# Ordering of PE and DVE around the last head's convolution, between the first batch's output tiles and the start of the feed-forward part

A Trainium2 kernel in raw Bass, reviewed for correctness before it was run.

## The reference

~~~python
import numpy as np
import jax
import jax.numpy as jnp
def _softmax(x, axis=-1):
    return jax.nn.softmax(x, axis=axis)
def _gelu(x):
    return jax.nn.gelu(x, approximate=True)
def _silu(x):
    return jax.nn.silu(x)
def _sigmoid(x):
    return jax.nn.sigmoid(x)
def _layernorm(x, axis=-1, eps=1e-05):
    m = jnp.mean(x, axis=axis, keepdims=True)
    v = jnp.var(x, axis=axis, keepdims=True)
    return (x - m) / jnp.sqrt(v + eps)
def _scatter_add(tgt, idx, src, axis=0):
    return tgt.at[idx].add(src)
def _segment_sum(src, seg, n):
    return jax.ops.segment_sum(src, seg, n)
kernel_name = 'mk_decoder_preln_d1_seqx_r4_133749'
def setup_inputs(seed: int=0):
    np.random.seed(seed)
    _w = jnp.asarray
    def _rec_inputs():
        import jax
        import jax.numpy as jnp
        _rk = jax.random.key(seed)
        x = 0.0003765 + 1 * jax.random.normal(jax.random.fold_in(_rk, 1), (8, 256, 512), jnp.float32)
        _lenS = 256 - jax.random.randint(jax.random.fold_in(_rk, 7), (8,), 0, max(1, 256 // 4) + 1, jnp.int32)
        _lenS2 = 256 - jax.random.randint(jax.random.fold_in(_rk, 8), (8,), 0, max(1, 256 // 4) + 1, jnp.int32)
        _ctx_2048P = jax.random.normal(jax.random.fold_in(_rk, 11), (8, 16, 512), jnp.float32)
        _ctx_2048c = jax.random.dirichlet(jax.random.fold_in(_rk, 511), 0.3 * jnp.ones((16,), jnp.float32), (8, 256))
        _ctx_2048t = jnp.einsum('bsk,bkd->bsd', _ctx_2048c, _ctx_2048P)
        _ctx_2048t = _ctx_2048t * jax.lax.rsqrt(jnp.mean(jnp.square(_ctx_2048t)) + 1e-12) * 0.953939
        ctx_2048 = -0.000292821 + 1.00034 * (_ctx_2048t + 0.3 * jax.random.normal(jax.random.fold_in(_rk, 611), (8, 256, 512), jnp.float32))
        return (x, ctx_2048)
    x, ctx_2048 = _rec_inputs()
    def _L0_attn_setup():
        import jax, jax.numpy as jnp
        import numpy as np
        import math
        N_HEADS = 32
        N_GROUPS = 8
        D_HEAD = 64
        D_MODEL = 512
        def _rope(x):
            S, D = (x.shape[-2], x.shape[-1])
            inv_freq = 1.0 / 10000.0 ** (jnp.arange(0, D, 2, dtype=jnp.float32) / D)
            freqs = jnp.arange(S, dtype=jnp.float32)[:, None] * inv_freq[None, :]
            cos = jnp.repeat(jnp.cos(freqs), 2, axis=-1)
            sin = jnp.repeat(jnp.sin(freqs), 2, axis=-1)
            x2 = x.reshape(*x.shape[:-1], D // 2, 2)
            rot = jnp.stack([-x2[..., 1], x2[..., 0]], axis=-1).reshape(x.shape)
            return x * cos + rot * sin
        key = jax.random.key(seed)
        ks = jax.random.split(key, 6)
        hidden_states = jax.random.normal(ks[0], (2, 512, D_MODEL), dtype=jnp.float32)
        s = 0.02
        Wq = jax.random.normal(ks[1], (D_MODEL, N_HEADS * D_HEAD), dtype=jnp.float32) * s
        Wk = jax.random.normal(ks[2], (D_MODEL, N_GROUPS * D_HEAD), dtype=jnp.float32) * s
        Wv = jax.random.normal(ks[3], (D_MODEL, N_GROUPS * D_HEAD), dtype=jnp.float32) * s
        Wo = jax.random.normal(ks[4], (N_HEADS * D_HEAD, D_MODEL), dtype=jnp.float32) * s
        bo = jnp.zeros((D_MODEL,), dtype=jnp.float32)
        return {'hidden_states': hidden_states, 'Wq': Wq, 'Wk': Wk, 'Wv': Wv, 'Wo': Wo, 'bo': bo}
    _L0_attn_all = _L0_attn_setup()
    _L0_attn_in = {k: v for k, v in _L0_attn_all.items() if k in ('Wq', 'Wk', 'Wv', 'Wo', 'bo')}
    del _L0_attn_all
    def _L0_xattn_setup():
        import jax, jax.numpy as jnp
        import numpy as np
        key = jax.random.key(seed)
        k1, k2, k3, k4, k5 = jax.random.split(key, 5)
        B, D_MODEL, L = (2, 256, 512)
        HEAD_DIM = 8
        H = D_MODEL // HEAD_DIM
        return {'k': jax.random.normal(k1, (B, D_MODEL, L), dtype=jnp.float32), 'v': jax.random.normal(k2, (B, D_MODEL, L), dtype=jnp.float32), 'q': jax.random.normal(k3, (B, D_MODEL, L), dtype=jnp.float32), 'ssm_kernel': jax.random.normal(k4, (H, L), dtype=jnp.float32), 'D': jax.random.normal(k5, (H,), dtype=jnp.float32), 'head_dim': HEAD_DIM}
    _L0_xattn_all = _L0_xattn_setup()
    _L0_xattn_in = {k: v for k, v in _L0_xattn_all.items() if k in ('ssm_kernel', 'D')}
    del _L0_xattn_all
    def _L0_ffn_setup():
        import jax, jax.numpy as jnp
        import numpy as np
        GROUP_SIZE = 64
        def ternary_quant(w_fp32, g=GROUP_SIZE):
            w = w_fp32.astype(jnp.bfloat16)
            w_g = w.reshape(-1, g)
            scale = jnp.clip(jnp.mean(jnp.abs(w_g), axis=-1, keepdims=True), 1e-08, None)
            q = jnp.clip(jnp.round(w_g / scale), -1, 1)
            w_hat = (q * scale).reshape(w.shape)
            return w + jax.lax.stop_gradient(w_hat - w)
        def rms_norm(x):
            eps = jnp.finfo(x.dtype).eps.astype(jnp.float32)
            xf = x.astype(jnp.float32)
            inv = jax.lax.rsqrt(jnp.mean(xf * xf, axis=-1, keepdims=True) + eps)
            return (xf * inv).astype(x.dtype)
        key = jax.random.key(seed)
        k1, k2, k3 = jax.random.split(key, 3)
        B, S, D = (2, 512, 512)
        H = 4 * D
        x = jax.random.normal(k1, (B, S, D), dtype=jnp.float32).astype(jnp.bfloat16)
        w_gate_up = jax.random.normal(k2, (2 * H, D), dtype=jnp.float32) * 0.02
        w_proj = jax.random.normal(k3, (D, H), dtype=jnp.float32) * 0.02
        return {'x': x, 'w_gate_up': w_gate_up, 'w_proj': w_proj}
    _L0_ffn_all = _L0_ffn_setup()
    _L0_ffn_in = {k: v for k, v in _L0_ffn_all.items() if k in ('w_gate_up', 'w_proj')}
    del _L0_ffn_all
    return {'x': x, 'ctx_2048': ctx_2048, 'L0_attn_Wq': _L0_attn_in['Wq'], 'L0_attn_Wk': _L0_attn_in['Wk'], 'L0_attn_Wv': _L0_attn_in['Wv'], 'L0_attn_Wo': _L0_attn_in['Wo'], 'L0_attn_bo': _L0_attn_in['bo'], 'L0_xattn_ssm_kernel': _L0_xattn_in['ssm_kernel'], 'L0_xattn_D': _L0_xattn_in['D'], 'L0_ffn_w_gate_up': _L0_ffn_in['w_gate_up'], 'L0_ffn_w_proj': _L0_ffn_in['w_proj']}
def reference(x, ctx_2048, L0_attn_Wq, L0_attn_Wk, L0_attn_Wv, L0_attn_Wo, L0_attn_bo, L0_xattn_ssm_kernel, L0_xattn_D, L0_ffn_w_gate_up, L0_ffn_w_proj):
    import jax
    import jax.numpy as jnp
    def _L0_attn_ref(hidden_states, Wq, Wk, Wv, Wo, bo):
        import jax, jax.numpy as jnp
        import numpy as np
        import math
        N_HEADS = 32
        N_GROUPS = 8
        D_HEAD = 64
        D_MODEL = 512
        def _rope(x):
            S, D = (x.shape[-2], x.shape[-1])
            inv_freq = 1.0 / 10000.0 ** (jnp.arange(0, D, 2, dtype=jnp.float32) / D)
            freqs = jnp.arange(S, dtype=jnp.float32)[:, None] * inv_freq[None, :]
            cos = jnp.repeat(jnp.cos(freqs), 2, axis=-1)
            sin = jnp.repeat(jnp.sin(freqs), 2, axis=-1)
            x2 = x.reshape(*x.shape[:-1], D // 2, 2)
            rot = jnp.stack([-x2[..., 1], x2[..., 0]], axis=-1).reshape(x.shape)
            return x * cos + rot * sin
        N, S, _ = hidden_states.shape
        n_rep = N_HEADS // N_GROUPS
        q = (hidden_states @ Wq).reshape(N, S, N_HEADS, D_HEAD).transpose(0, 2, 1, 3)
        k = (hidden_states @ Wk).reshape(N, S, N_GROUPS, D_HEAD).transpose(0, 2, 1, 3)
        v = (hidden_states @ Wv).reshape(N, S, N_GROUPS, D_HEAD).transpose(0, 2, 1, 3)
        q = _rope(q)
        k = _rope(k)
        k = jnp.repeat(k, n_rep, axis=1)
        v = jnp.repeat(v, n_rep, axis=1)
        scores = jnp.einsum('bhsd,bhtd->bhst', q, k)
        slopes = 2.0 ** (-(jnp.arange(1, N_HEADS + 1, dtype=jnp.float32) * 8.0 / N_HEADS))
        pos = jnp.arange(S, dtype=jnp.float32)
        alibi = -jnp.abs(pos[:, None] - pos[None, :])[None] * slopes[:, None, None]
        scores = (scores + alibi[None]) / math.sqrt(D_HEAD)
        scores = 30.0 * jnp.tanh(scores / 30.0)
        causal = jnp.tril(jnp.ones((S, S), dtype=bool))
        scores = jnp.where(causal[None, None], scores, -jnp.inf)
        probs = jax.nn.softmax(scores, axis=-1)
        ctx = jnp.einsum('bhst,bhtd->bhsd', probs, v)
        ctx = ctx.transpose(0, 2, 1, 3).reshape(N, S, N_HEADS * D_HEAD)
        return ctx @ Wo + bo
    def _L0_xattn_ref(k, v, q, ssm_kernel, D, head_dim):
        import jax, jax.numpy as jnp
        import numpy as np
        B, HD, L = k.shape
        H = HD // head_dim
        fft_size = 2 * L
        k_ = k.reshape(B, H, head_dim, L)
        v_ = v.reshape(B, H, head_dim, L)
        q_ = q.reshape(B, H, head_dim, L)
        kv = jnp.einsum('bhil,bhjl->bijhl', k_, v_)
        kv_f = jnp.fft.rfft(kv, n=fft_size)
        kernel_f = jnp.fft.rfft(ssm_kernel, n=fft_size)
        y = jnp.fft.irfft(kv_f * kernel_f, n=fft_size)[..., :L]
        out = y + kv * D[None, None, None, :, None]
        out = jnp.einsum('bijhl,bhil->bjhl', out, q_)
        out = jnp.transpose(out, (0, 2, 1, 3)).reshape(B, H * head_dim, L)
        return out.astype(k.dtype)
    def _L0_ffn_ref(x, w_gate_up, w_proj):
        import jax, jax.numpy as jnp
        import numpy as np
        GROUP_SIZE = 64
        def ternary_quant(w_fp32, g=GROUP_SIZE):
            w = w_fp32.astype(jnp.bfloat16)
            w_g = w.reshape(-1, g)
            scale = jnp.clip(jnp.mean(jnp.abs(w_g), axis=-1, keepdims=True), 1e-08, None)
            q = jnp.clip(jnp.round(w_g / scale), -1, 1)
            w_hat = (q * scale).reshape(w.shape)
            return w + jax.lax.stop_gradient(w_hat - w)
        def rms_norm(x):
            eps = jnp.finfo(x.dtype).eps.astype(jnp.float32)
            xf = x.astype(jnp.float32)
            inv = jax.lax.rsqrt(jnp.mean(xf * xf, axis=-1, keepdims=True) + eps)
            return (xf * inv).astype(x.dtype)
        wq_gu = ternary_quant(w_gate_up)
        gu = jnp.einsum('bsd,hd->bsh', x, wq_gu)
        gate, up = jnp.split(gu, 2, axis=-1)
        h = jax.nn.silu(gate) * up
        hn = rms_norm(h)
        wq_p = ternary_quant(w_proj)
        return jnp.einsum('bsh,dh->bsd', hn, wq_p)
    x = x + _L0_attn_ref(_layernorm(x, axis=-1), L0_attn_Wq, L0_attn_Wk, L0_attn_Wv, L0_attn_Wo, L0_attn_bo)
    x = x + _L0_xattn_ref(ctx_2048, ctx_2048, _layernorm(x, axis=-1), L0_xattn_ssm_kernel, L0_xattn_D, 8)
    x = x + _L0_ffn_ref(_layernorm(x, axis=-1), L0_ffn_w_gate_up, L0_ffn_w_proj)
    return x
_drawn_inputs = setup_inputs
def setup_inputs(seed=0):
    import zlib
    import numpy as np
    out = dict(_drawn_inputs(seed))
    spreads = {'L0_attn_bo': (0.0, 0.1)}
    factors = {'L0_attn_Wq': 4.55, 'L0_attn_Wk': 4.544, 'L0_ffn_w_gate_up': 5.229, 'L0_ffn_w_proj': 5.222}
    for name, (base, spread) in spreads.items():
        noise = np.random.default_rng([zlib.crc32(name.encode()), seed]).standard_normal(out[name].shape)
        drawn = base * np.exp(spread * noise) if base else spread * noise
        out[name] = jnp.asarray(drawn.astype(out[name].dtype))
    for name, factor in factors.items():
        out[name] = (out[name] * factor).astype(out[name].dtype)
    return out
~~~

## The kernel before

This version failed with a data race:

~~~text
PsumBankConflict: PSUM bank conflict (core 0): PE WRITE(bank) and the earlier DVE READ(bank) both use PSUM bank 7, partitions 0-31, and nothing orders them: the earlier instruction is DVE instruction #1021 and engine PE is only synchronized with DVE instructions through #1017. Two engines may not access one 2048-byte PSUM bank within the same 32-partition quadrant at the same time, reads included and whether or not their bytes overlap (here partitions 0-127 on DVE and 0-127 on PE): the bank is one single-ported RAM per partition and the hardware does not arbitrate. On trn2 the NEFF runs to completion and NRT reports TRAINIUM_NC_ERROR_TYPE_PSUM_COLLISION (NRT_EXEC_COMPLETED_WITH_ERR, code 1004), a colliding read can return corrupted data and a colliding Activation or DVE write is mostly dropped; measured for every pairing of a PE write, an Activation read or write and a DVE read or write in one block, clean across quadrants and across banks. Order the two with a semaphore wait, or put them on different banks. (neuron-cc's scheduler fences such pairs, in a pass concourse does not run; Tile serializes the accesses to each PSUM bank.)
Prior Instruction I-6882 : DVE TensorTensor out=[dt.float32@prod_set+2108:[[4096, 128], [512, 4], [1, 4]]] in=[dt.float32@bank_set+2080:[[4096, 128], [512, 4], [1, 4]], dt.float32@qT_set+341:[[11264, 128], [2816, 4], [1, 4]]] op=AluOpType.mult 
[cut]
~~~

Parts that the change does not touch are left out, as marked.

~~~python
import itertools
from contextlib import ExitStack
import concourse.bass as bass
import numpy as np
from concourse import mybir
F32 = mybir.dt.float32
F16 = mybir.dt.float16
BF16 = mybir.dt.bfloat16
I32 = mybir.dt.int32
ALU = mybir.AluOpType
ACT = mybir.ActivationFunctionType
AX_X = mybir.AxisListType.X
AX_XY = mybir.AxisListType.XY
ABSMAX = bass.bass_isa.ReduceOp.absmax
P = 128
B, S, D = 8, 256, 512
TT = S // P
DB = D // P
NH, NG, DH = 32, 8, 64
REP = NH // NG
KV = NG * DH
HALF = DH // 2
K_UNITS = KV // (2 * P)
UNITS = K_UNITS + NG
LATE = 3
EARLY = UNITS - LATE
KEY_UNITS = {0: 0, 5: 1}
QUERY_UNITS = {n: g for g, n in enumerate(n for n in range(UNITS) if n not in KEY_UNITS)}
UNIT_OF_KEYS = {j: n for n, j in KEY_UNITS.items()}
UNIT_OF_QUERIES = {g: n for n, g in QUERY_UNITS.items()}
CB = NH * DH // P
CAUSAL = S + P
HM, HD = 32, 8
ND = HD // 2
NP = HD * ND + HD // 2
WRAP = HD + ND - 1
LB = D // P
HID = 4 * D
HB = HID // P
GROUP = 64
AHEAD = 4
WQT = (2 * HID * D + D * HID) // (P * 512) // B
GUT = 2 * HID // P // B
LN_EPS = 1e-5
RMS_EPS = float(np.finfo(np.float32).eps)
ACT_SCALE = 2.0 ** 8
W_TOP = 2.0 ** 13
QK_DOWN = 2.0 ** -16
V_DOWN = 2.0 ** -17
SQ = 32
Q_PIECES, O_PIECES = 4, 8
O_SHIFT = 2
RING = 3
BIAS_SCALE = 2.0 ** 8
BIAS_ROWS = 6
W_FLOOR = 2.0 ** -3
ROOT_BIAS = 2.0 ** 64
SCALES = 2 + Q_PIECES + 1
SCALE_STEPS = 5
CAP = 30.0
SLOPES = [float(np.float32(2.0) ** np.float32(-(h + 1) * 8.0 / NH)) for h in range(NH)]
def decoder_layer(nc, x, ctx_pairs, wq, wk, wv, wo, bo, kern, dcoef, w_gu, w_p, rope_cos, rope_sin, key_bias, query_bias,
                  ident, out):
    x2_d = nc.dram_tensor("x2_scratch", (B * S, D), F32).ap()
    halves_d = nc.dram_tensor("unit_halves", (UNITS, 4, HALF, REP, S), F16).ap()
    kpad_d = nc.dram_tensor("kernel_padded", (HM, P + D), F32).ap()
    guq_d = nc.dram_tensor("gate_up_ternary", (2 * HID, D), BF16).ap()
    pq_d = nc.dram_tensor("proj_ternary", (D, HID), BF16).ap()
# ... lines 69 to 75 left out
    with ExitStack() as stack:
        def sem(name):
            return stack.enter_context(nc.semaphore(name))
        def sb_in(where):
            return lambda name, shape, dt=F32: where.enter_context(nc.sbuf_tensor(name, shape, dt))
        sb = sb_in(stack)
        bank = stack.enter_context(nc.psum_tensor("bank", [P, 8, 512], F32))
# ... lines 83 to 188 left out
        CUT_SLOT = 2
        w_cut = sc[:, CUT_SLOT].bitcast(BF16).rearrange("p (t n) -> p t n", t=WQT)
        I_K, I_V, I_O = 0, 3, 6
        I_Q = (1, 2, 4, 5)
        TOP_AT = ((7, 0), (6, 0), (7, 2), (7, 3), (7, 0), (7, 1), (1, 0))
# ... lines 194 to 196 left out
        WEIGHTS = {
# ... lines 198 to 201 left out
        BY_ROWS = range(I_K + 1, I_O)
        WO_BY_MAX, WO_BY_ROWS = (0, 1, 3, 5), (2, 4, 6, 7)
# ... lines 204 to 284 left out
        first_staged = sem("first_staged")
        first_mixed = sem("first_mixed")
        staged = sem("staged")
        to_filled = sem("to_filled")
# ... lines 289 to 309 left out
        N_ROPE = 2
        QUANT_STORES = 16 * (1 + WQT - GUT)
        STEPS = NG + 2
        WO_AFTER = 5
        WO_SEEN = 4
# ... lines 315 to 317 left out
        TAIL_SUM_AT, TAIL_BOTH = 5, 3 * HB // 4
        PLACED_K, PLACED_Q = 16 * 3, 16 * 2
        QUANT_STEPS = 11
        THRESHOLDS, DIGITS = 4, 8
        TURN = 512
        GU_TURNS = 2 * HID // TURN
        TURNS = GU_TURNS + HID // TURN
        SC_BANKS, PV_BANKS, WO_BANKS = (0, 1, 2), (3, 6, 7), (4, 5)
        def unit_bank(n):
            return SC_BANKS[(n + 2) % 3] if n < EARLY else WO_BANKS[(n - EARLY) % 2]
        FIRST_BANKS = (2, 0, 1, 5, 6, 3, 4, 5, 4, 5)
        AHEAD_BANKS = (4, 5, 4)
        def pv_bank(g, o):
            return PV_BANKS[(2 * g + o) % 3]
        STORES = UNITS // 2
# ... lines 333 to 487 left out
        def _(pe):
# ... lines 489 to 598 left out
                        for i in range(TT):
                            turn(b + 1, i)
                left = range(STEPS - WO_AFTER, NG)
                for n in range(EARLY):
                    project(b + 1, n)
                    if n < len(left):
                        output(b, left[n])
            def turn_x2(n):
                pe.wait_ge(h2_done, n + 1)
                if n >= len(X2_BANKS):
                    pe.wait_ge(qT_free, n - len(X2_BANKS) + 1)
                for k in range(LB):
                    mm = pe.transpose(bank[:, x2_bank(n), k * P:(k + 1) * P], hbuf[:, n % (2 * TT), k * P:(k + 1) * P], ident_s[:])
                mm.then_inc(t2_filled, 1)
            def last_batch():
                b = B - 1
                for step in range(STEPS):
                    filler(b, step)
                    if step < NG:
                        scores(b, step)
                    if step >= 2:
                        values(b, step - 2, False)
                    if step == NG:
                        pe.wait_ge(tanh_done, NG * B)
                    for n in X2_AT[step] if step in X2_AT else ():
                        turn_x2(n)
                for g in range(STEPS - WO_AFTER, NG):
                    output(b, g)
                    for n in X2_AT[STEPS + g]:
                        turn_x2(n)
            def top(n):
                where, part = TOP_AT[n]
                square, ones = square_and_ones(n)
                if n in BY_ROWS:
                    pe.wait_ge(row_squared, n)
                    if n > I_Q[0]:
                        pe.wait_ge(wscale_step, SCALE_STEPS * (n - 1) + 1)
                else:
                    pe.wait_ge(squared, 1 if n == I_K else 2)
                if n == I_O:
                    pe.wait_ge(fills, 4)
                pe.matmul(bank[:, where, part * P:(part + 1) * P], ones, square, start=True, stop=True).then_inc(top_filled, 1)
            def first_batch():
                pe.wait_ge(ident_in, 16)
                for i in range(TT):
                    turn(0, i)
                pe.wait_ge(fills, 3)
                top(I_K)
                top(I_Q[0])
                pe.wait_ge(w_lo_done, I_K + 1)
                top(I_Q[1])
                project(0, 0, True)
                pe.wait_ge(w_lo_done, I_Q[0] + 1)
                project(0, 1, True)
                top(I_V)
                project(0, 2, True)
                pe.wait_ge(w_lo_done, I_Q[1] + 1)
                project(0, 3, True)
                top(I_Q[2])
                for n in range(4, 6):
                    project(0, n, True)
                scores(0, 0, True)
                top(I_Q[3])
                pe.wait_ge(w_lo_done, I_V + 1)
                project_values(0, 0, True)
                scores(0, 1, True)
                project_values(0, 1, True)
                pe.wait_ge(w_lo_done, I_Q[2] + 1)
                for n in range(6, 8):
                    project(0, n, True)
                for step in range(2, STEPS):
                    if step == 3:
                        pe.wait_ge(w_lo_done, I_Q[3] + 1)
                    if 3 <= step < 5:
                        project(0, step + 5, True)
                    if step < NG:
                        scores(0, step, True)
                    values(0, step - 2, True)
                    if step == NG + 1:
                        pe.wait_ge(tanh_done, NG)
                        top(I_O)
                    if 6 <= step < 6 + len(AHEAD_BANKS):
                        project(1, step - 6, to=AHEAD_BANKS[step - 6])
                    if step == 5:
                        pe.wait_ge(unit_turned, UNITS)
                        for i in range(TT):
                            turn(1, i, WO_BANKS[0])
                for n in range(len(AHEAD_BANKS), EARLY):
                    project(1, n)
                    if n == 3:
                        pe.wait_ge(unit_turned, UNITS + len(AHEAD_BANKS))
                    for g in range(2 * (n - 3), 2 * (n - 2)):
                        pe.wait_ge(wo_lo_done, g + 1)
                        output(0, g)
            first_batch()
            with pe.Fori(1, B - 1) as b:
                attend(b)
            last_batch()
            def convolve_some(n, batches, rows):
                p = n % 2
                for l in rows:
                    dst = bank[:, 4 * p + l, :].rearrange("p (b c) -> p b c", c=HD * HD)[:, batches, 0:NP]
                    for m in range(l + 1):
                        d = l - m
                        mm = pe.matmul(dst, toep[:, n, d * P:(d + 1) * P], kv[:, p, m * B + batches.start:m * B + batches.stop, :],
                                       start=(m == 0), stop=(m == l))
                return mm
            def convolve(h, n):
                pe.wait_ge(kv_ready, h + 1)
                convolve_some(n, slice(0, B), range(LB)).then_inc(y_filled, 1)
            pe.wait_ge(qT_free, X2_EARLY)
            pe.wait_ge(pv_free, 2 * NG * B)
            convolve(0, 0)
            for n in range(X2_EARLY, B * TT):
                turn_x2(n)
            pe.wait_ge(qT_free, TT * B)
            pe.wait_ge(wo_undone, TT * B)
            convolve(1, 1)
            for h in range(2, AHEAD):
                pe.wait_ge(y_free, h - 1)
                convolve(h, h)
            with pe.Fori(1, HM // AHEAD - 1) as q:
                for n in range(AHEAD):
                    pe.wait_ge(y_free, AHEAD * q + n - 1)
                    convolve(AHEAD * q + n, n)
            for n in range(AHEAD - 1):
                pe.wait_ge(y_free, HM - AHEAD + n - 1)
                convolve(HM - AHEAD + n, n)
            def turn_out_tile(i, to):
                for k in range(LB):
                    mm = pe.transpose(bank[:, to + i, k * P:(k + 1) * P], stage[:, k, i * P:(i + 1) * P], ident_s[:])
                mm.then_inc(to_filled, 1)
            def turn_out(b):
                pe.wait_ge(staged, b + 1)
                for i in range(TT):
                    turn_out_tile(i, OUT)
            def turn_h3(b, to=OUT):
                for i in range(TT):
                    pe.wait_ge(h3_done, TT * b + i + 1)
                    for k in range(DB):
                        mm = pe.transpose(bank[:, to + i, k * P:(k + 1) * P], hbuf[:, i, k * P:(k + 1) * P], ident_s[:])
                    mm.then_inc(t3_filled, 1)
            def up(b, p, n, guarded):
                if n == 0:
                    pe.wait_ge(h3_lo_done, TT * (b + 1))
                if guarded:
                    pe.wait_ge(hid_done, HB // 2 * b + n - 1)
                for half in range(2):
                    for t in range(2):
                        dst = bank[:, 2 * half + n % 2, t * S:(t + 1) * S]
                        col = half * HID + (2 * n + t) * P
                        for k in range(DB):
                            pe.matmul(dst, guT[:, k, col:col + P], h3_hi[p][:, k, :], start=(k == 0), stop=False)
                            mm = pe.matmul(dst, guT[:, k, col:col + P], h3_lo[p][:, k, :], start=False, stop=(k == DB - 1))
                mm.then_inc(up_filled, 1)
            def sum_squares(b, p, tail=False):
                pe.wait_ge(sqsum_done, HB // 2 * (b + 1))
                if not tail:
                    pe.wait_ge(y_done, TT * b)
                for t in range(2):
                    mm = pe.matmul(bank[:, 0 if tail else 4, 0:S], ones[:], sqsum[:, p, t * S:(t + 1) * S], start=(t == 0), stop=(t == 1))
                mm.then_inc(sum_filled, 1)
            def down(b, last=False, tail=False):
                hi, lo, to = (tail_hi, tail_lo, 6) if tail else (hn_hi, hn_lo, 4)
                for c in range(HB):
                    if c == TURN3_AT and not (last or tail):
                        turn_h3(b + 2)
                    if c == TAIL_SUM_AT and last:
                        sum_squares(b + 1, 1, tail=True)
                    if c % 4 == 0:
                        pe.wait_ge(hn_lo_done, 4 * b + c // 4 + 1)
                    for i in range(TT) if not tail or c < TAIL_BOTH else ():
                        pe.matmul(bank[:, to + i, :], hi[:, c, i * P:(i + 1) * P], pT[:, c, :], start=(c == 0), stop=False)
                        mm = pe.matmul(bank[:, to + i, :], lo[:, c, i * P:(i + 1) * P], pT[:, c, :], start=False,
                                       stop=(c == HB - 1))
                        if c == HB - 1:
                            mm.then_inc(down_filled, 1)
                for i in range(TT) if tail else ():
                    for c in range(TAIL_BOTH, HB):
                        pe.matmul(bank[:, to + i, :], hi[:, c, i * P:(i + 1) * P], pT[:, c, :], start=False, stop=False)
                        mm = pe.matmul(bank[:, to + i, :], lo[:, c, i * P:(i + 1) * P], pT[:, c, :], start=False,
                                       stop=(c == HB - 1))
                    mm.then_inc(down_filled, 1)
            def ffn(b, p, first=False, last=False):
                for n in range(HB // 2):
                    up(b, p, n, not first or n >= 2)
                    if n == 1 and not first:
                        sum_squares(b - 1, 1 - p)
                    if n == (FIRST_OUT_AT if first else OUT_AT) and not last:
                        turn_out(b + 1)
                    if first and n == FIRST_TURN3_AT:
                        turn_h3(b + 1)
                if not first:
                    down(b - 1, last)
            pe.wait_ge(y_free, HM - 2)
            pe.wait_ge(kv_ready, HM)
            convolve_some(AHEAD - 1, slice(0, 1), range(LB)).then_inc(y_first_filled, 1)
            pe.wait_ge(y_free, HM - 1)
            pe.wait_ge(first_staged, 1)
            turn_out_tile(0, FIRST_OUT)
            convolve_some(AHEAD - 1, slice(1, B), (3, 2))
            pe.wait_ge(staged, 1)
            turn_out_tile(1, FIRST_OUT)
            convolve_some(AHEAD - 1, slice(1, B), (1, 0)).then_inc(y_filled, 1)
            turn_h3(0, FIRST_TURN3)
            pe.wait_ge(tern_in, 16 * TURNS)
            ffn(0, 0, first=True)
            pe.wait_ge(ones_done, 1)
            ffn(1, 1)
            with pe.Fori(1, B // 2 - 1) as i:
                ffn(2 * i, 0)
                ffn(2 * i + 1, 1)
            ffn(B - 2, 0)
            ffn(B - 1, 1, last=True)
            down(B - 1, tail=True)
        @block.scalar
        def _(act):
            def high(b, i, at=0):
                act.wait_ge(t_filled, TT * b + i + 1)
                act.activation(hT_hi[:, :, i * P:(i + 1) * P], bank[:, at + i, :].rearrange("p (k s) -> p k s", k=DB),
                               ACT.Copy, scale=ACT_SCALE).then_inc(hT_hi_done, 1)
            def take_values(b, i):
                act.wait_ge(v_filled, TT * b + i + 1)
                act.activation(v1[:, i, :, 0:DH], bank[:, WO_BANKS[i], :].rearrange("p (g c) -> p g c", g=NG),
                               ACT.Copy, scale=V_DOWN).then_inc(v_ready, 1)
            def high_weight(n):
                raw, hi, _ = WEIGHTS[n]
                act.wait_ge(wscale_step, SCALE_STEPS * (n + 1))
                act.activation(hi, raw, ACT.Copy, scale=wscale[:, n:n + 1]).then_inc(w_hi_done, 1)
            def sum_wo_rows(c):
                act.wait_ge(wo_in[c], 16)
                n = WO_BY_ROWS.index(c)
                if n:
                    act.wait_ge(wo_row_summed, n)
                act.activation(wo_hi[0], wo_raw[c], ACT.Square, accum_out=wmax_row[:, n:n + 1]).then_inc(wo_row_summed, 1)
            def square_wo_maxima():
                act.wait_ge(wpiece_done, len(WO_BY_MAX))
                act.activation(wmax_row[:, len(WO_BY_ROWS):O_PIECES], wmax_piece[:], ACT.Square).then_inc(wo_row_summed, 1)
            def high_wo(c):
                if c == 0:
                    act.wait_ge(wscale_step, SCALE_STEPS * (I_O + 1))
                    act.wait_ge(wo_in[0], 16)
                if c >= O_SHIFT:
                    act.wait_ge(wo_lo_done, c - O_SHIFT + 1)
                act.activation(wo_hi[c], wo_raw[c], ACT.Copy, scale=wscale[:, I_O:I_O + 1]).then_inc(wo_hi_done, 1)
            def take_sums(b, g, first):
                for o in range(2):
                    act.wait_ge(pv_filled, 2 * (NG * b + g) + o + 1)
                    if o == 0 and (g or not first):
                        act.wait_ge(rsum_turned, NG * b + g)
                    last = act.copy(rsum[o * DH:(o + 1) * DH], bank[DH:P, pv_bank(g, o), :])
                last.then_inc(sums_copied, 1)
            def high_ctx(b, g, first):
                act.wait_ge(pv_free, 2 * (NG * b + g) + 2)
                if g == 0 and not first:
                    act.wait_ge(wo_filled, TT * b)
                act.activation(ctx_hi[:, 2 * g:2 * g + 2, :], ctx32[:, g % 2], ACT.Copy).then_inc(ctx_hi_done, 1)
            def high_unit(b, n, first=False):
                act.wait_ge(unit_summed, UNITS * b + n + 1)
                if n >= 2 or not first:
                    act.wait_ge(unit_stored[n % 2], 16 * (STORES * b + n // 2))
                act.copy(halves[:, n % 2, 0], parts[:, n % RING, 0]).then_inc(unit_hi_done, 1)
            def round_share(f):
                act.wait_ge(wffn_in, 32 * (f + 1))
                act.copy(w_bf[:], wffn[:]).then_inc(w_rounded, 1)
            def spread(f, what, dst, step, part):
                rows = slice(part * (WQT // 2), (part + 1) * (WQT // 2))
                act.wait_ge(quant_step, QUANT_STEPS * f + step)
                act.copy(dst[:, rows].rearrange("p t (n c) -> p t n c", c=GROUP),
                         what[:, rows].unsqueeze(3).to_broadcast([P, WQT // 2, 512 // GROUP, GROUP])
                         ).then_inc(spread_done, 1)
            def soften(b, g):
                s = sc[:, g % 3]
                act.wait_ge(sc_filled, NG * b + g + 1)
                act.activation(s.rearrange("p (n c) -> p n c", n=3), bank[:, 0:3, :], ACT.Tanh,
                               scale=cap_scale[:, g // 2:g // 2 + 1]).then_inc(tanh_done, 1)
                act.wait_ge(tanh_done, NG * b + g + 1)
                act.activation(s, s, ACT.Exp, scale=CAP).then_inc(exp_done, 1)
            def attend(b):
                for step in range(STEPS):
                    if step == CUT_SLOT:
                        act.wait_ge(quant_step, QUANT_STEPS * (b - 1) + DIGITS)
                    if step < NG:
                        soften(b, step)
                    if step < TT:
                        take_values(b, step)
                    if step >= 2:
                        take_sums(b, step - 2, False)
                    if step == NG:
                        for i in range(TT):
                            high(b + 1, i)
                    if step >= 3:
                        high_ctx(b, step - 3, False)
                    if 2 <= step < 2 + LATE:
                        high_unit(b, EARLY + step - 2)
                    if step == NG:
                        round_share(b)
                high_ctx(b, NG - 1, False)
                for n in range(EARLY):
                    high_unit(b + 1, n)
                    if 1 <= n < 3:
                        spread(b, gthr, w_cut, THRESHOLDS, n - 1)
                    elif 3 <= n < 5:
                        spread(b, gscale, w_by, THRESHOLDS, n - 3)
            def take_x2(n):
                act.wait_ge(t2_filled, n + 1)
                src = bank[:, x2_bank(n), :].rearrange("p (l h r) -> p l h r", l=LB, r=HD)
                heads = slice(n % TT * (HM // TT), (n % TT + 1) * (HM // TT))
                dst = qT[:, :, n // TT, heads, :]
                act.copy(dst[:, :, :, 0:HD], src)
                act.copy(dst[:, :, :, HD:WRAP], src[:, :, :, 0:WRAP - HD]).then_inc(qT_free, 1)
            def last_batch():
                b = B - 1
                for step in range(STEPS):
                    if step == CUT_SLOT:
                        act.wait_ge(quant_step, QUANT_STEPS * (b - 1) + DIGITS)
                    if step < NG:
                        soften(b, step)
                    if step < TT:
                        take_values(b, step)
                    if step >= 2:
                        take_sums(b, step - 2, False)
                    if step >= 3:
                        high_ctx(b, step - 3, False)
                    if 2 <= step < 2 + LATE:
                        high_unit(b, EARLY + step - 2)
                    if step == 5:
                        round_share(b)
                    if step == 7:
                        for part in range(2):
                            spread(b, gthr, w_by, THRESHOLDS, part)
                    for n in X2_AT[step] if step in X2_AT else ():
                        take_x2(n)
                high_ctx(b, NG - 1, False)
                for g in range(STEPS - WO_AFTER, NG):
                    for n in X2_AT[STEPS + g]:
                        take_x2(n)
                for n in range(X2_EARLY, B * TT):
                    take_x2(n)
            def sum_rows(n):
                raw, hi, _ = WEIGHTS[n]
                act.wait_ge(w_in[n], 16)
                act.activation(hi, raw, ACT.Square, accum_out=wmax[:, n:n + 1]).then_inc(row_summed, 1)
                act.wait_ge(row_summed, n)
                act.activation(square_and_ones(n)[0], ident_s[:], ACT.Copy, scale=wmax[:, n:n + 1]).then_inc(row_squared, 1)
            def first_batch():
                act.wait_ge(ident_in, 16)
                sum_rows(I_Q[0])
                for i in range(TT):
                    high(0, i)
                high_weight(I_K)
                high_weight(I_Q[0])
                sum_rows(I_Q[1])
                sum_rows(I_V)
                high_weight(I_Q[1])
                sum_rows(I_Q[2])
                high_unit(0, 0, True)
                high_unit(0, 1, True)
                high_weight(I_V)
                sum_rows(I_Q[3])
                high_unit(0, 2, True)
                high_weight(I_Q[2])
                high_unit(0, 3, True)
                soften(0, 0)
                act.wait_ge(fills, 3)
                take_values(0, 0)
                high_unit(0, 4, True)
                soften(0, 1)
                take_values(0, 1)
                high_unit(0, 5, True)
                high_weight(I_Q[3])
                round_share(0)
                high_unit(0, 6, True)
                for step in range(2, STEPS):
                    if step < NG:
                        soften(0, step)
                    take_sums(0, step - 2, True)
                    if step >= 3:
                        high_ctx(0, step - 3, True)
                    if step == 5:
                        for i in range(TT):
                            high(1, i, WO_BANKS[0])
                    if 7 <= step < 7 + len(AHEAD_BANKS):
                        high_unit(1, step - 7)
                    if step < 5:
                        high_unit(0, step + 5, True)
                    for c in {6: (2,), 7: (4,), 8: (6, 7)}.get(step, ()):
                        sum_wo_rows(c)
                    if step == NG:
                        square_wo_maxima()
                    if step == NG + 1:
                        for c in range(O_SHIFT):
                            high_wo(c)
                high_ctx(0, NG - 1, True)
                high_wo(O_SHIFT)
                for n in range(len(AHEAD_BANKS), EARLY):
                    for c in range(2 * n - 3, 2 * n - 1):
                        if c < O_PIECES:
                            high_wo(c)
                    high_unit(1, n)
                for part in range(2):
# ... lines 1000 to 1059 left out
            stage_first(0)
            act.wait_ge(first_mixed, 3)
            stage_first(1)
            high3(0, 0, FIRST_TURN3)
# ... lines 1064 to 1074 left out
        def _(dve):
# ... lines 1076 to 1527 left out
            one, others = slice(0, LB * B, B), slice(1, LB * B)
            gather(HM - 3, 1, one).then_inc(first_mixed, 1)
            dve.wait_ge(y_first_filled, 1)
            mix_behind(HM - 1, 1, one)
            dve.wait_ge(first_mixed, 1)
            mix_ahead(HM - 1, 1, one).then_inc(first_mixed, 1)
            dve.wait_ge(first_mixed, 2)
            gather(HM - 1, 1, one, terms=HD)
            residual_tile(0, 0, FIRST_OUT)
            gather(HM - 2, 0, one).then_inc(first_mixed, 1)
            residual_tile(0, 1, FIRST_OUT)
            for i in range(TT):
# ... lines 1540 to 1734 left out
def kernel(x, ctx_2048, L0_attn_Wq, L0_attn_Wk, L0_attn_Wv, L0_attn_Wo, L0_attn_bo, L0_xattn_ssm_kernel, L0_xattn_D,
# ... lines 1736 to 1750 left out
    aps = [nc.dram_tensor(n, a.shape, mybir.dt.from_np(a.dtype), kind="ExternalInput").ap() for n, a in arrays.items()]
    out = nc.dram_tensor("out", (B, S, D), F32, kind="ExternalOutput").ap()
# ... lines 1753 to 1756 left out
~~~

## The change

The last head's convolution is done for batch 0 alone first, so that this batch's output can be staged, transposed and normalised early. The other seven batches are convolved into the same four PSUM banks while that happens. The change makes PE wait for `first_mixed` to reach 2, the point where DVE has finished multiplying batch 0's results out of those banks, before it writes them again. The transpose of the first output tile stays ahead of the wait, so it still overlaps with DVE's work.

~~~diff
--- before.py
+++ after.py
@@ -795,8 +795,9 @@
             convolve_some(AHEAD - 1, slice(0, 1), range(LB)).then_inc(y_first_filled, 1)
             pe.wait_ge(y_free, HM - 1)
             pe.wait_ge(first_staged, 1)
             turn_out_tile(0, FIRST_OUT)
+            pe.wait_ge(first_mixed, 2)
             convolve_some(AHEAD - 1, slice(1, B), (3, 2))
             pe.wait_ge(staged, 1)
             turn_out_tile(1, FIRST_OUT)
             convolve_some(AHEAD - 1, slice(1, B), (1, 0)).then_inc(y_filled, 1)
~~~

## The check

The check is the build for the chip, then a run in the instruction-level simulator with its race detector on. The run must end, and the outputs must be finite and agree with the reference within bounds. The ways it can end:

A. it passes
B. a data race: two accesses to the same memory (SBUF, PSUM or DRAM) that nothing orders, a PSUM bank conflict among them
C. a semaphore race: a wait that different increments can meet, or an increment or clear that is not ordered with a wait and can change what the wait sees
D. deadlock or hang: instructions wait on each other for ever, whether the build finds the cycle, the simulator stops, or the run times out
E. NaN or inf turns up in an output or on the way
F. wrong values: finite, but they differ from the reference by more than the check allows
G. a read of memory that was never written or still holds another tile's data, or an access out of bounds
H. the build refuses the kernel: no space, an operand or instruction that the hardware rules do not allow, or a check of the builder such as low-precision accumulation
I. the chip stops the program with an error

## The review, before the run

**Banks 4–7, the reported conflict.** `convolve_some(AHEAD - 1, ...)` has n = 3, so p = 1 and `bank[:, 4 * p + l, :]` is banks 4 to 7. The batch-0 pass fills columns 0 to 35 of each.

The reported DVE read starts at element 2080 = 4·512 + 32, with four steps of 512 and four elements. That is columns 32–35 of banks 4 to 7. Its other operand starts at `qT` element 341 = 31·11, which is head 31, q rows 0–3. Its `prod` offset 2108 = 2048 + 60 lies in the p = 1 half. This fits the final half-group of `mix_behind(HM - 1, 1, one)`.

PE's second write begins with row 3, bank 7. Before the change it followed only `y_free` at HM − 1 and `first_staged`, and neither covers head 31. The PSUM page says an engine pair on one bank and quadrant collides even on disjoint columns, so writing only batches 1–7 does not help.

**Does the new wait cover every reader?** DVE runs `mix_behind(HM - 1, 1, one)`, then `mix_ahead(HM - 1, 1, one).then_inc(first_mixed, 1)`. The earlier increment is on `gather(HM - 3, 1, one)`, so the value 2 comes from `mix_ahead`. The detector counts DVE progress in program order ("through #1017"), so that increment also covers `mix_behind`.

The next DVE call, `gather(HM - 1, 1, one, terms=HD)`, should sum products in SBUF; its body is not shown. One wait guards both row groups, (3, 2) and (1, 0), since both follow it on PE.

**Deadlock.** To reach 2, DVE needs `y_first_filled` at 1, which PE raises on the batch-0 pass before any of these waits. It also needs `first_mixed` at 1, its own increment. DVE's wait for PE's first output tile would come later, in `residual_tile(0, 0, FIRST_OUT)`, and `turn_out_tile(0, FIRST_OUT)` is issued before the new wait.

After it, PE waits for `staged` at 1. ACT should give that in `stage_first(1)`, after `first_mixed` at 3, from `gather(HM - 2, 0, one)`. That gather follows the first residual tile, whose transpose is already issued. No cycle appears.

**Semaphore counts.** The visible increments of `first_mixed` are three, all on DVE in program order. DVE waits for 1 and 2, PE for 2, ACT for 3. No visible line clears it or raises it from another engine.

**`y_filled` and `y_free`.** `convolve` runs for heads 0, 1, 2–3, 4–27 and 28–30, which is 31 increments; the last `.then_inc(y_filled, 1)` makes 32. `y_free` at 30 frees head 29 (p = 1) before the batch-0 pass. `y_free` at 31 frees head 30 (banks 0–3) before the output transposes.

**Accumulation flags.** The second pass sets `start` at m = 0 in a bank where batch 0's group has already stopped and, now, been read. Clearing the bank's bits harms nothing.

**Output tiles.** Tile i uses bank `to + i`, so DVE can read tile 0 while PE writes tile 1 or banks 6 and 7, provided `FIRST_OUT` lies in banks 0–3. Its value is not shown, but the guard on `y_free` at HM − 1 only makes sense for those banks. ACT's second staging presumably writes other columns of `stage` than the first transpose reads.

**Feed-forward start.** `up` waits for `h3_lo_done` at TT before touching banks 0–3, behind both residual tiles and both readers of the h3 transposes. Nothing here moved.

**Numerics, shapes, build.** No operand, dtype or value changes; a wait is the only addition.

**Least trust.** The hidden body of `mix_ahead` must return its last bank-reading instruction. The code after the old failure point may also hold a second ordering fault that the earlier stop concealed, notably the split staging and the reuse of `FIRST_OUT` and `FIRST_TURN3`. The visible counts show none.

A 0.84, B 0.07, C 0.01, D 0.02, E 0.005, F 0.03, G 0.01, H 0.01, I 0.005

Forecast: A

## The result

The version passed the check.

## Why

The evidence is two runs that differ by one line. Without `pe.wait_ge(first_mixed, 2)` the run stopped on a PSUM bank conflict. With it the check passed. The wait therefore removes the reported fault, and no other fault stopped the run after it.

**What collided.** The DVE read starts at element 2080 = 4·512 + 32, with four steps of 512. It reads columns 32–35 of banks 4 to 7. Its `qT` offset 341 = 31·11 gives batch 0 and head 31. On PE, `convolve_some(AHEAD - 1, ...)` has n = 3, so p = 1 and the same four banks. Row 3 comes first in `(3, 2)`, which is bank 7, the bank in the report. PE writes only batches 1–7, but the tool text says it does not matter "whether or not their bytes overlap".

**Why the older waits did not help.** `y_free` at HM − 1 = 31 covers heads 0 to 30. `first_staged` gave no sufficient order either: the report says PE was synchronized with DVE only through #1017, and the read was #1021.

**Why the value 2 is right.** On DVE the increments stand in this order: `gather(HM - 3, 1, one).then_inc(first_mixed, 1)`, then `mix_behind(HM - 1, 1, one)`, then `mix_ahead(HM - 1, 1, one).then_inc(first_mixed, 1)`. Value 1 comes before head 31's products begin, so waiting for 1 would leave the conflict (not run). Value 2 comes after both mix calls.

**Why the place is right.** The wait stands ahead of the first rewrite, rows 3 and 2. Rows 1 and 0 stand behind `pe.wait_ge(staged, 1)` as well. If `stage_first(1)` raises `staged`, as its place after `act.wait_ge(first_mixed, 3)` suggests, those rows were already ordered before the change. A wait placed after the `(3, 2)` call would then have mended nothing (not run).

**Why it does not hang.** DVE needs `y_first_filled`, which PE raises earlier, and `first_mixed` at 1, its own increment. The first output tile's transpose is issued before the new wait. Value 3 comes only after `residual_tile(0, 0, FIRST_OUT)`. Waiting for 3 ahead of `turn_out_tile(0, FIRST_OUT)` would close a cycle if that residual waits for the transposed tile, as its operand suggests (not run).

**Counts and values.** The heads give 1 + 1 + 2 + 24 + 3 = 31 increments of `y_filled`, and the last call makes 32. The second pass sets `start` in banks where batch 0's groups have stopped and been read. Clearing the written-bits there loses no partial sum.

**Not settled.** The bodies of `mix_behind`, `mix_ahead`, `gather`, `residual_tile` and `stage_first` are left out. Which of the two mix calls contains #1021, and why PE's knowledge ended at #1017, can only be inferred. The values of `FIRST_OUT` and `FIRST_TURN3` are not visible; for them the pass is the evidence.

## On a chip

The simulator pass supports the ordering, but it does not show that the chip's results stay within the same bounds. Nothing shown is a run on a chip.

## The review in hindsight

The forecast was right. The step that decided it was asking "Does the new wait cover every reader?" and placing both mix calls between the increments that make `first_mixed` 1 and 2. Decoding the report's offsets into banks 4–7 and head 31 tied the wait to the very read that had collided, and following the first tile's transpose ahead of the wait closed the deadlock question.

One point was left less sharp than the code allows. "One wait guards both row groups" is true, but the review had itself put `staged` behind `first_mixed` at 3. Following that chain would have shown that rows 1 and 0 were probably ordered already, that `(3, 2)` was the exposed call, and why the wait had to stand ahead of it.

The naming of `mix_behind` as the reader rests on lines that are left out, and the review rightly worded it as a fit.

## What to carry to other kernels

When a PSUM bank is written again for other columns, order the new write after every earlier read or write of the bank by another engine: the Trainium skill, in "PSUM — Partial Sum Buffer", says disjoint columns of one bank and quadrant still collide. For an added wait, list the increments of the semaphore in the producer's order and check that the awaited value comes after the last reader. Then check that the wait stands before the first rewrite, and that everything the waiting engine must supply, directly or through other engines, before the producer can reach that value is issued ahead of it.
